# A change to a kernel

A Trainium2 kernel in Tile. Each change is traced through the code before it is run; then its result is given, and at the end why.

## The inputs

From the reference program:

~~~python
kernel_name = 'mk_conv_seq_d2_conv_nhwc96_6575f0'
~~~

The reference program's inputs, by name, type and shape:

~~~text
x: float32 [4, 128, 96, 96]
L0_conv_g_w: float32 [64, 128]
L0_conv_g_b: float32 [64]
L0_conv_theta_w: float32 [64, 128]
L0_conv_theta_b: float32 [64]
L0_conv_phi_w: float32 [64, 128]
L0_conv_phi_b: float32 [64]
L0_conv_W_w: float32 [128, 64]
L0_conv_W_b: float32 [128]
L0_conv_bn_gamma: float32 [128]
L0_conv_bn_beta: float32 [128]
L0_conv_bn_mean: float32 [128]
L0_conv_bn_var: float32 [128]
L1_conv_g_w: float32 [64, 128]
L1_conv_g_b: float32 [64]
L1_conv_theta_w: float32 [64, 128]
L1_conv_theta_b: float32 [64]
L1_conv_phi_w: float32 [64, 128]
L1_conv_phi_b: float32 [64]
L1_conv_W_w: float32 [128, 64]
L1_conv_W_b: float32 [128]
L1_conv_bn_gamma: float32 [128]
L1_conv_bn_beta: float32 [128]
L1_conv_bn_mean: float32 [128]
L1_conv_bn_var: float32 [128]
~~~

## The kernel

This version passes the check below. Parts that the changes do not touch are left out, as marked.

~~~python
from contextlib import ExitStack
import concourse.bass as bass
import concourse.tile as tile
from concourse import mybir
from concourse.bass import ts
from concourse.masks import make_identity
from concourse._compat import with_exitstack
F32 = mybir.dt.float32
I32 = mybir.dt.int32
AF = mybir.ActivationFunctionType
ALU = mybir.AluOpType
AX = mybir.AxisListType
PSUM = bass.MemoryType.PSUM
P = 128
B, C, CI, H, W = 4, 128, 64, 96, 96
HW = H * W
NK = (H // 2) * (W // 2)
QT = 512
NQ = HW // QT
KT = 128
NKT = NK // KT
GT = 6
CC = 4 * W
MC = 384
NMC = NK // MC
BN_EPS = 1e-5
PARAMS = ["g_w", "g_b", "theta_w", "theta_b", "phi_w", "phi_b", "W_w", "W_b",
          "bn_gamma", "bn_beta", "bn_mean", "bn_var"]
PT = 2 * QT
NP = HW // PT
KB = 2
NB = NKT // KB
FIRST = 7
NU = 4
UB = 3
UN = 4 * W
UK = UN // 4
TB = NKT // 2
STEPS = (8, 9, 11, 12, 14, 17, 20, 23)
THETAS = 6
ALONE = (1, 10)
LOADS = (4, 12)
STORE = 3
DRAIN = 15
MIX = 22
FOLDS = (8, 9, 11, 12, 15), (17, 18, 20, 21, 24)
HALVES = (11, 1)
SOON = 8
NORM, PROJECT = (1, 11), (3, 13)
PREPARE = (1, 4, 10)
SQ = 32
EXPS = 5
WARM = (5, 3)
CYCLE = 2 * NB
ORDER = ((0, 0), (1, 0), (0, 1), (2, 0), (1, 1), (3, 0), (2, 1), (3, 1))
# ... lines 56 to 62 stand in the diff
    nc = tc.nc
    const = ctx.enter_context(tc.tile_pool(name="const", bufs=1))
    prep = ctx.enter_context(tc.tile_pool(name="prep", bufs=1))
    xp = ctx.enter_context(tc.tile_pool(name="xp", bufs=3))
    kvp = ctx.enter_context(tc.tile_pool(name="kvp", bufs=2))
    work = ctx.enter_context(tc.tile_pool(name="work", bufs=2))
    rowp = ctx.enter_context(
        tc.tile_pool(name="rowp", bufs=2, space=bass.MemoryType.DRAM)
    )
    ps_sc = ctx.enter_context(tc.tile_pool(name="ps_sc", bufs=2, space=PSUM))
    ps_av = ctx.enter_context(tc.tile_pool(name="ps_av", bufs=1, space=PSUM))
    ps_misc = ctx.enter_context(tc.tile_pool(name="ps_misc", bufs=2, space=PSUM))
    engines = {mybir.EngineType.PE, mybir.EngineType.DVE, mybir.EngineType.Activation,
               mybir.EngineType.SP, mybir.EngineType.Pool}
    ctx.enter_context(tc.manual_schedule(engines=engines))
    ident = const.tile([P, P], F32, name="ident")
    make_identity(nc, ident)
    eps = const.tile([P, 1], F32, name="eps")
    nc.vector.memset(eps, BN_EPS)
    nshift = const.tile([P, 1], F32, name="nshift")
    nc.vector.memset(nshift, -SHIFT)
    ones = const.tile([P, CI], F32, name="ones")
    nc.vector.memset(ones, 1.0)
    extra = len(ORDER) * NP + 1
    notes = const.tile([P, extra + 2, 2], F32, name="notes")
    nc.vector.memset(notes, 0.0)
    square_rows = const.tile([SQ, P], F32, name="square_rows")
    stage = const.tile([P, NK], F32, name="stage")
    pooled = const.tile([P, UB * UK], F32, name="pooled")
    pooled_g = const.tile([P, 2, UB * UK], F32, name="pooled_g")
    sums = [const.tile([P, 2, UN], F32, name=f"sums_{i}") for i in range(2)]
    parts = const.tile([P, SQ], F32, name="parts")
    nc.vector.memset(parts, 1.0)
    limits = const.tile([P, 2], F32, name="limits")
    for i, limit in enumerate((SUM_MAX, 1.0 / SUM_MIN)):
        nc.vector.memset(limits[:, i : i + 1], limit)
    def new_x(b):
        return xp.tile([C, HW], F32, tag="x", name=f"x_{b}")
    third, used = new_x(2), [5 * HW // 6]
    def slice_of(n):
        used[0] += n
        return third[:, used[0] - n : used[0]]
    def load_part(b, xt, i, n):
        src = x[b].rearrange("c h w -> c (h w)")
        nc.sync.dma_start(out=xt[:, ts(i, HW // n)], in_=src[:, ts(i, HW // n)])
# ... lines 108 to 112 left out
    def as_row(src):
        return src.rearrange("(o c) -> o c", o=1)
    def transposed(src, rows, cols, name, ps=None):
        if ps is None:
            ps = ps_misc.tile([P, QT], F32, tag="misc", name=f"{name}_ps")
        nc.tensor.transpose(ps[:cols, :rows], src, ident[:rows, :rows])
        t = const.tile([cols, rows], F32, name=name)
        nc.vector.tensor_copy(t, ps[:cols, :rows])
        return t
    def turned(dst, src):
        squares = [(i, j) for i in range(src.shape[0] // SQ) for j in range(src.shape[1] // SQ)]
        def step(some):
            for i, j in some:
                nc.vector.transpose(dst[ts(j, SQ), ts(i, SQ)], src[ts(i, SQ), ts(j, SQ)])
        return [lambda n=n: step(squares[n : n + 4]) for n in range(0, len(squares), 4)]
    class Layer:
        def __init__(self, l, p):
            self.l, self.p, self.col = l, p, {}
        def load_gphi(self, engines):
            self.gphi_nat = prep.tile([2 * CI, C], F32, tag="gphi_nat", name=f"gphi_nat_{self.l}")
            for i, key in enumerate(("g", "phi")):
# ... lines 134 to 137 left out
        def load_W(self, engine):
            self.W_nat = slice_of(CI)
            engine.dma_start(out=self.W_nat, in_=self.p["W_w"])
            self.g_b = slice_of(CI)
# ... lines 142 to 147 left out
        def make_scale(self):
            self.W_bn = slice_of(CI)
# ... lines 150 to 152 left out
            nc.vector.tensor_scalar(self.W_bn, self.W_nat, self.inv, None, ALU.mult)
# ... lines 154 to 156 left out
        def steps_mixed(self):
# ... lines 158 to 162 left out
            def crossed():
                nc.scalar.copy(m[low, 3, :], theta[high])
                nc.scalar.copy(m[high, 1:3, :], w[low].rearrange("p (i c) -> p i c", i=2))
                nc.scalar.copy(m[high, 5, :], theta[low])
# ... lines 167 to 172 left out
                sub(m[high, 0, :], w[high, g], m[high, 1, :])
            def upper():
                for i in (1, 2):
                    sub(m[high, i, :], m[high, i, :], w[high, phi])
                sub(m[high, 3, :], w[high, g], w[high, phi])
                sub(m[high, 4, :], w[high, g], theta[high])
                sub(m[high, 5, :], m[high, 5, :], theta[high])
            def crossed_again():
                nc.scalar.copy(m[high, 6, :], m[low, 6, :])
                nc.scalar.copy(m[low, 0, :], m[high, 0, :])
            def last():
                add(m[high, 6, :], m[high, 6, :], w[high, phi])
            return [crossed, lower, upper, crossed_again, last]
        def steps_theta(self):
            self.theta = const.tile([C, CI], F32, name=f"thetaT_{self.l}")
            return turned(self.theta, self.theta_nat)
        def steps_W(self):
            W = self.W = const.tile([2 * CI, C], F32, name=f"WT_{self.l}")
            both = lambda: nc.scalar.copy(W[CI:, :], W[:CI, :])
            return [self.make_scale] + turned_later(W[:CI, :], self) + [both, self.make_shift]
        def make_shift(self):
            nc.vector.tensor_mul(self.g_b, self.g_b, self.W_bn)
            through = prep.tile([C, 1], F32, name=f"through_{self.l}")
            nc.vector.tensor_reduce(through, self.g_b, AX.X, ALU.add)
            shift = const.tile([C, 1], F32, name=f"shift_{self.l}")
            nc.vector.tensor_sub(shift, self.col["W_b"], self.col["bn_mean"])
            nc.vector.scalar_tensor_tensor(
                shift, shift, self.inv, self.col["bn_beta"], op0=ALU.mult, op1=ALU.add
            )
            nc.vector.tensor_add(shift, shift, through)
            self.shift = shift
        def split_shift(self):
            self.upper, self.lower = (
                const.tile([C, 1], F32, name=f"shift_{self.l}_{i}") for i in range(2)
            )
            for i, both in enumerate((self.upper, self.lower)):
                for h in range(2):
                    nc.scalar.copy(both[ts(h, CI), :], self.shift[ts(i, CI), :])
    def turned_later(dst, layer):
        made = []
        def step(n):
            if not made:
                made.extend(turned(dst, layer.W_bn))
            made[n]()
# ... lines 217 to 225 stand in the diff
        def own(self, l):
            return ts(l, CI), ts(1 - l, CI)
        def left(self, l):
            return ws[l].W[ts(l, CI), :CI]
        def right(self, l):
            return ws[l].W[ts(l, CI), CI:]
        def squares(self, l):
# ... lines 233 to 243 stand in the diff
                    ps[ts(h, CI), :], lhsT=ones[:CI, :], rhs=self.total[:CI, :],
                    start=True, stop=True,
                )
            nc.vector.reciprocal(self.alpha, ps)
# ... lines 248 to 320 stand in the diff
                self.square, rest, big, rest, op0=ALU.mult, op1=ALU.mult
            )
            nc.vector.tensor_reduce(self.total[:, :1], self.square, AX.X, ALU.add)
            nc.vector.tensor_scalar(
                notes[:, extra, :1], self.total[:, :1], self.own_alpha,
                SUM_MAX / RESIDUAL / big, ALU.mult, ALU.mult,
            )
        def note_growth(self):
            for l, w in enumerate(ws):
                nc.vector.tensor_tensor(self.square, w.B, w.B, op=ALU.mult)
                nc.vector.tensor_reduce(self.total[:, :1], self.square, AX.X, ALU.add)
                nc.vector.tensor_scalar(
# ... lines 333 to 351 stand in the diff
            rows = prep.tile([SQ, C], F32, name=f"rows_{name}")
        nc.vector.memset(rows, 0.0)
        for i, (w, key) in enumerate(wanted):
            n = w.p[key].shape[0]
            engine.dma_start(
                out=rows[i : i + 1, :].rearrange("o (h n) -> o h n", n=n),
                in_=as_row(w.p[key]).unsqueeze(1).to_broadcast([1, C // n, n]),
            )
        def make():
            cols = const.tile([C, SQ], F32, name=f"cols_{name}")
            for step in turned(cols, rows):
                step()
            for i, (w, key) in enumerate(wanted):
                w.col[key] = cols[:, i : i + 1]
        return make
    def two_banks(name):
        return [ps_misc.tile([P, QT], F32, tag="misc", name=f"{name}_{i}") for i in range(2)]
    def crosswise(part, take):
        def half(step):
            for c in range(2):
                for i in range(2):
                    out, lhsT, rhs = part(i, ts(i ^ step, CI), c)
                    nc.tensor.matmul(out, lhsT=lhsT, rhs=rhs, start=step == 0, stop=step == 1)
        return (lambda: half(0)), (lambda: half(1)), take
    class Block:
        def __init__(self, xt, w, store, name):
            self.xt, self.w, self.store, self.name = xt, w, store, name
            self.whole, self.gphi = False, stage
        def begin_keys(self):
            name = self.name
            self.phi = kvp.tile([P, NK], F32, tag="phi", name=f"phi_{name}")
            self.gT = kvp.tile([P, NKT, CI], F32, tag="gT", name=f"gT_{name}")
            self.centre = kvp.tile([P, 1], F32, tag="centre", name=f"centre_{name}")
            if not self.whole:
                self.thetas = rowp.tile([P, HW // 2], F32, tag="thetas", name=f"thetas_{name}")
        def keys_of(self, k, c, h):
            if self.whole:
                return self.phi[ts(h, CI), ts(2 * k + c, CI)]
            plane = h if k < TB else 1 - h
            return self.planes()[ts(h, CI), plane, ts(2 * (k % TB) + c, CI)]
        def planes(self):
            return self.phi.rearrange("p (i n) -> p i n", i=2)
        def chunk(self, k, rows):
            first, height, left, width = ((0, 8, 0, 64), (8, 8, 0, 64), (0, 16, 64, 32))[k % 3]
            first += k // 3 * 16
            pixels = self.xt[rows, :].rearrange("p (h w) -> p h w", w=W)
            return pixels[:, first : first + height, left : left + width]
# ... lines 399 to 406 left out
        def products(self, k, ps, upper=True, lower=True):
# ... lines 408 to 410 left out
            cols = slice(0 if upper else QT // 2, QT if lower else QT // 2)
            for c in range(2):
                nc.tensor.matmul(
                    ps[ts(c, CI), cols], lhsT=self.w.gphi[:, ts(c, CI)],
                    rhs=pixels[:, some, :], start=True, stop=True,
                )
        def banks(self, j):
            name = f"gphi_ps_{self.name}_{j}"
# ... lines 419 to 425 left out
        def pooled(self, j):
            pss = self.banks(j)
            for step in (self.products, self.pool):
                for i in range(2):
                    step(j * KB + i, pss[i])
# ... lines 431 to 440 left out
        def chunks(self, j):
            pss = two_banks(f"gphi_ps_{self.name}_{j}")
# ... lines 443 to 447 left out
            def take():
                for i in range(2):
                    self.pool(j * KB + i, pss[i])
            return crosswise(part, take)
        def centring(self, n):
            centre, gphi = self.centre, self.gphi
            nc.vector.tensor_reduce(centre[CI:, :], gphi[CI:, : n * KT], AX.X, ALU.add)
            nc.vector.tensor_scalar(
                centre[CI:, :], centre[CI:, :], -1.0 / (n * KT), None, ALU.mult
            )
        def centred(self, keys):
            nc.scalar.activation(
                self.phi[CI:, keys], self.gphi[CI:, keys], AF.Identity, bias=self.centre[CI:, :]
            )
        def copied(self, keys):
            nc.scalar.copy(self.phi[:CI, keys], self.phi[CI:, keys])
# ... lines 464 to 466 left out
        def square(self, i, k):
# ... lines 468 to 473 left out
    class Unit:
        def __init__(self, blk, u):
            self.blk, self.u, self.name = blk, u, f"{blk.name}_{u}"
            self.s = stage.rearrange("p (i n) -> p i n", n=UN)
            self.half = sums[1][:CI, :, : UN // 2]
            self.steps = (
# ... lines 480 to 489 left out
        def build(self):
            low, high = slice(0, CI), slice(CI, P)
            one, two = sums
            def load(dst, src):
                return lambda: nc.sync.dma_start(out=dst(), in_=src())
            def add(dst, src):
                return lambda: nc.gpsimd.dma_start(out=dst(), in_=src(), accum_op=ALU.add)
# ... lines 497 to 500 left out
            return [
                (2, load(of(two, high), x(0, low))),
                (3, load(lambda: self.half, lambda: self.pixels(0, high)[:, :, UN // 2 :])),
# ... lines 504 to 517 left out
        def both(self, *some):
            self.pss = two_banks(f"unit_ps_{self.name}")
            self.A, self.B = (ps[:, :UN] for ps in self.pss)
            for c in range(2):
                for bank, (lhsT, rhs) in zip(self.pss, some):
                    nc.tensor.matmul(
                        bank[ts(c, CI), :UN], lhsT=lhsT, rhs=rhs[:, c, :], start=True, stop=True
# ... lines 525 to 537 left out
        def split_rest(self):
            self.part(self.mixed(slice(0, CI), 0), self.half, 1)
        def split_sum(self):
            for i in range(2):
                cols = ts(i, UN // 2)
                nc.scalar.copy(self.s[:, 5, cols], self.pss[i][:, cols])
        def second(self):
# ... lines 545 to 548 left out
            nc.scalar.copy(self.s[:, 4, :], self.A)
        def second_sum(self):
            nc.vector.tensor_add(self.s[:, 3, :], self.s[:, 4, :], self.B)
        def third(self):
# ... lines 553 to 556 left out
            nc.scalar.copy(self.s[:, 1, :], self.A)
        def third_sum(self):
            nc.vector.tensor_add(self.s[:, 5, :], self.s[:, 5, :], self.A)
            nc.vector.tensor_sub(self.s[:, 2, :], self.s[:, 1, :], self.B)
            nc.vector.tensor_add(self.s[:, 3, :], self.s[:, 3, :], self.s[:, 2, :])
        def fourth(self):
# ... lines 563 to 567 left out
            nc.scalar.copy(self.s[:, 0, :], self.A)
        def fourth_sum(self):
            nc.vector.tensor_add(self.s[:, 1, :], self.s[:, 1, :], self.A)
            nc.vector.tensor_add(self.s[:, 5, :], self.s[:, 0, :], self.B)
# ... lines 572 to 576 left out
        def fifth_sum(self):
            nc.vector.tensor_sub(self.s[:, 1, :], self.s[:, 1, :], self.A)
            nc.vector.tensor_sub(self.s[:, 2, :], self.B, self.s[:, 2, :])
            nc.vector.tensor_sub(self.s[:, 0, :], self.s[:, 0, :], self.B)
# ... lines 581 to 586 left out
        def sixth_sum(self):
            bias = self.blk.w.col["theta_b"]
            nc.vector.tensor_add(self.s[:, 2, :], self.s[:, 2, :], self.B)
            nc.vector.scalar_tensor_tensor(
                self.s[:, 3, :], self.A, bias, self.s[:, 1, :], op0=ALU.add, op1=ALU.subtract
            )
            nc.vector.tensor_sub(self.s[:, 4, :], self.s[:, 4, :], self.A)
# ... lines 594 to 601 left out
        def seventh_sum(self):
            bias = self.blk.w.col["theta_b"]
            for i, ps in ((1, self.B), (4, self.A)):
# ... lines 605 to 611 left out
        def eighth_sum(self):
            nc.vector.tensor_sub(self.s[:, 4, :], self.s[:, 4, :], self.A)
            nc.vector.tensor_sub(self.s[:, 0, :], self.s[:, 0, :], self.A)
            nc.vector.tensor_add(self.s[:, 0, :], self.s[:, 0, :], self.B)
# ... lines 616 to 618 left out
        def pool(self, side, j, i):
            to = pooled if side else pooled_g[:, self.u % 2, :]
            nc.vector.tensor_reduce(
                to[:, ts(j, UK)].rearrange("p (h w) -> p h w", w=W // 2),
# ... lines 623 to 626 left out
        def pools(self):
# ... lines 628 to 631 left out
            ] + (
                [(23, lambda: self.square(0)), (24, lambda: self.square(1))] if self.u % 2 else []
            ) + ([(23, self.centring), (26, self.spread)] if self.u == 0 else [(24, self.spread)])
        def centring(self):
            centre = self.blk.centre
            nc.vector.tensor_reduce(centre[:CI, :], pooled[:CI, :], AX.X, ALU.add)
            nc.vector.tensor_scalar(
                centre[:CI, :], centre[:CI, :], -1.0 / (UB * UK), None, ALU.mult
            )
        def spread(self):
            src = pooled.rearrange("p (b k) -> p b k", k=32)
            planes = self.blk.planes().rearrange("p i (t k) -> p i t k", k=KT)
            if self.u == 0:
                nc.scalar.copy(self.blk.centre[CI:, :], self.blk.centre[:CI, :])
            dst = planes[:, :, :, ts(self.u, 32)]
            nc.scalar.activation(dst[:, 0], src, AF.Identity, bias=self.blk.centre)
            for h in range(2):
                nc.scalar.copy(dst[ts(1 - h, CI), 1], dst[ts(h, CI), 0])
# ... lines 650 to 658 left out
        def take_mix(self):
            self.mixed_g = stage[:, 2 * UN : 2 * UN + 2 * UB * UK]
            for side in range(2):
                nc.scalar.copy(
                    self.mixed_g[:, ts(side, UB * UK)], self.pss[side][:, : UB * UK]
                )
        def square(self, c):
            src = self.mixed_g[ts(c, CI), :].rearrange("p (b k) -> p b k", k=32)
            for i in range(CI // 32):
                nc.vector.transpose(
                    self.blk.gT[ts(self.u - 1 + c, 32), :, ts(i, 32)], src[ts(i, 32)]
                )
    class Pair:
        def __init__(self, blk, p, number):
            self.blk, self.p, self.number = blk, p, number
            self.name = f"{blk.name}_{p}"
            self.es = {}
            self.last = number == len(ORDER) * NP - 1
            self.folded = not blk.whole and number < late
        def weights(self, h, c):
            rows = ts(h, CI)
            if self.blk.whole:
                return self.blk.w.W[rows, ts(c, CI)]
            return self.blk.w.B[rows, :] if c else ident[rows, rows]
        def runs(self, full):
            if self.blk.whole:
# ... lines 685 to 695 left out
        def theta_alone(self):
# ... lines 697 to 705 left out
            def take():
                self.take_theta(pss[0])
                nc.vector.tensor_add(self.th, self.th, pss[1])
            return make, take
        def take_theta(self, ps):
            if self.number == 2:
                self.th = slice_of(QT)
            else:
                self.th = work.tile([P, QT], F32, tag="theta", name=f"theta_{self.name}", bufs=2)
            nc.scalar.activation(self.th, ps, AF.Identity, bias=self.blk.w.col["theta_b"])
        def scores(self, k, rowwise=False):
            ps = ps_sc.tile([P, PT], F32, tag="sc", name=f"sc_{self.name}_{k}")
# ... lines 718 to 723 left out
            e = work.tile([P, PT], F32, tag="exp", name=f"exp_{self.name}_{k}", bufs=EXPS)
# ... lines 725 to 733 left out
        def values(self, k):
# ... lines 735 to 744 left out
            if k == NKT - 1 and not self.last:
                self.halves = work.tile([P, PT], F32, tag="halves", name=f"halves_{self.name}")
                nc.scalar.copy(self.halves, self.av)
        def last_denominators(self):
            n = QT // 2
            self.rc = self.sum[:, :QT]
            own, other = self.rc[:, :n], self.rc[:, n:]
            den = ps_sc.tile([P, PT], F32, tag="sc", name="den_last_ps")[:, :n]
            for part in (self.sum, self.es[NKT - 1]):
                for i in range(2):
                    for h in range(2):
                        nc.tensor.matmul(
                            den[ts(2 * h + i, SQ), :], lhsT=ones[:, :SQ],
# ... lines 758 to 760 left out
            for k in range(n // P):
                nc.vector.reciprocal(own[:, ts(k, P)], den[:, ts(k, P)])
            nc.vector.tensor_reduce(notes[:, self.number, :1], den, AX.X, ALU.add)
            for k in range(n // P):
                cols = ts(k, P)
                nc.scalar.activation(
                    other[:, cols], own[:, cols], AF.Identity,
                    accum_out=notes[:, self.number + k, 1:],
                )
                for h in range(2):
                    even, odd = (slice(q * SQ, (q + 1) * SQ) for q in (2 * h, 2 * h + 1))
                    nc.scalar.copy(other[even, cols], own[odd, cols])
                    nc.gpsimd.tensor_copy(own[odd, cols], own[even, cols])
        def folds(self):
# ... lines 775 to 800 left out
            def turn():
                turned, m = self.turned[:, :n], n // SQ
                nc.vector.transpose(turned, folded())
                nc.vector.tensor_reduce(
                    parts[:, :m], turned.rearrange("p (b k) -> p b k", k=SQ), AX.X, ALU.add
                )
                both = work.tile([P, 2, SQ], F32, tag="both", name=f"both_{self.name}", bufs=1)
                nc.vector.transpose(both[:, 0, :], parts)
                nc.vector.reciprocal(both[:, 1, :], both[:, 0, :])
                nc.vector.tensor_reduce(notes[:, self.number, :], both, AX.X, ALU.add)
                self.rc = self.halves[:, QT:]
                row = rowp.tile([2, QT], F32, tag="row", name=f"row_{self.name}")
# ... lines 813 to 825 left out
        def turn(self, h):
# ... lines 827 to 831 left out
            nc.vector.tensor_reduce(
                parts[:, ts(h, QT // SQ)],
                self.turned.rearrange("p (b k) -> p b k", k=SQ), AX.X, ALU.add,
            )
        def invert(self):
            four = square_rows.rearrange("p (k q) -> p k q", q=SQ)
            both = work.tile([P, 2, SQ], F32, tag="both", name=f"both_{self.name}", bufs=1)[:SQ]
            for k in range(P // SQ):
                nc.vector.transpose(four[:, k, :], parts[ts(k, SQ), :])
            nc.vector.tensor_reduce(
                both[:, 0, :], four.rearrange("p k q -> p q k"), AX.X, ALU.add
            )
            nc.vector.reciprocal(both[:, 1, :], both[:, 0, :])
            nc.vector.tensor_reduce(notes[:SQ, self.number, :], both, AX.X, ALU.add)
# ... lines 846 to 863 left out
        def multiply(self):
            self.pss = two_banks(f"W_ps_{self.name}")
            n = QT // 2
            if self.folded:
                for c in range(2):
                    for h in range(2):
                        nc.tensor.matmul(
                            self.pss[h][ts(c, CI), :n], lhsT=self.blk.w.B[ts(h, CI), :],
# ... lines 872 to 880 left out
        def add_top(self):
            here, top = self.runs(self.blk.xt), self.halves[:, QT:]
            nc.scalar.activation(top, self.y, AF.Identity, bias=self.blk.w.upper)
# ... lines 884 to 887 left out
        def add(self):
            here = self.runs(self.blk.xt)
            w, n = self.blk.w, QT // 2
            if self.folded:
                for h in range(2):
                    nc.scalar.activation(
                        self.y[:, ts(h, n)], self.pss[h][:, :n], AF.Identity, bias=w.lower
# ... lines 895 to 901 left out
            elif self.number < late:
                for h in range(2):
                    nc.scalar.activation(
                        self.halves[:, ts(h, QT)], self.pss[h], AF.Identity,
# ... lines 906 to 921 left out
        def finish(self, check, result):
# ... lines 923 to 935 left out
            nc.tensor.matmul(
                pss[1][1][:, :n], lhsT=ident, rhs=part(self.blk.xt, 1)[:, 1, :],
# ... lines 938 to 950 left out
            for i in range(2):
                here = part(self.blk.xt, i)
                for h in range(2):
                    dst, ps = here[:, h, :], pss[i][h][:, :n]
                    if i and h:
                        nc.scalar.activation(dst, ps, AF.Identity, bias=self.blk.w.shift)
# ... lines 957 to 961 left out
    def thetas(both):
        pss = two_banks(f"theta_ps_{both[0].name}")
# ... lines 964 to 969 left out
        def take():
            for i in range(2):
                both[i].take_theta(pss[i])
        return crosswise(part, take)
    ws = [Layer(l, p) for l, p in enumerate(layers)]
    ws[0].load_gphi((nc.scalar, nc.sync))
    xs = {0: load_x(0, 12)}
    ws[0].load_theta(nc.scalar)
    first_cols = columns(
        [(ws[0], "theta_b"), (ws[0], "bn_var"), (ws[1], "bn_var")], "first", nc.scalar,
# ... lines 980 to 982 left out
    rest = ("bn_gamma", "bn_beta", "bn_mean", "W_b")
    other_cols = columns(
        [(w, key) for w in ws for key in rest] + [(ws[1], "theta_b")], "other", nc.sync
    )
    for w in ws:
        w.load_W(nc.sync)
    blocks = []
    for b, l in ORDER:
        store = out[b].rearrange("c h w -> c (h w)") if l else None
        blocks.append(Block(None, ws[l], store, f"{b}_{l}"))
    def set_x(n):
        blocks[n].xt = xs[ORDER[n][0]]
    def begin(n):
        blocks[n].begin_keys()
    late = len(blocks) * NP - 2
    blocks[0].whole = True
    pairs = [Pair(blk, p, n * NP + p) for n, blk in enumerate(blocks) for p in range(NP)]
    total = len(pairs) * NB
    warm = ps_av.tile([P, PT], F32, tag="av", name="warm_ps")
    def busy(n):
        for i in range(n):
            nc.tensor.matmul(warm[:, :P], lhsT=ident, rhs=ident, start=True, stop=True)
    set_x(0)
    begin(0)
    b0 = blocks[0]
    busy(WARM[0])
    ws[0].make_gphi()
    for step in ws[0].steps_theta():
        step()
# ... lines 1012 to 1015 left out
    for j in range(1, FIRST):
# ... lines 1017 to 1029 left out
        for i, k in {2: [(0, 0)], 3: [(0, 1)], 4: [(0, 2)], 5: [(0, 3)], 6: [(1, 0), (1, 1)]}.get(j, []):
            b0.square(i, k)
        if j == 1:
            for w in ws:
# ... lines 1034 to 1036 left out
    after = {8: [other_cols]}
    def then(t, step):
        after[t] = after.get(t, []) + [step]
    fold = Fold()
# ... lines 1041 to 1045 left out
    def parts_of(w, what, times):
        for i, t in enumerate(times):
            then(t, lambda i=i: part(w, what, i))
    for i, step in enumerate(ws[0].steps_mixed()):
        then(3 + i, step)
    parts_of(ws[0], "W", (9, 9, 10, 12, 17))
    parts_of(ws[1], "W", (9, 10, 11, 13, 28))
    then(9, lambda: ws[1].load_gphi((nc.sync, nc.sync)))
    then(9, lambda: ws[1].load_theta(nc.sync))
    for l in range(2):
        then(12 + l, lambda l=l: fold.squares(l))
        then(38 + l, ws[l].split_shift)
    slow = [CYCLE + i // len(PREPARE) * CYCLE + PREPARE[i % len(PREPARE)] for i in range(11)]
    parts_of(ws[1], "gphi", slow[:4])
    parts_of(ws[1], "theta", slow[4:6])
    parts_of(ws[1], "mixed", slow[6:])
    keys = {3 * j: (0, FIRST + j) for j in range(NB - FIRST)}
    squares = {0: [(1, 2)], 1: [(1, 3)], 5: [(2, k) for k in range(4)]}
    stages, tails, mixes, units = {}, {}, {}, {}
    def later(t, step):
        tails.setdefault(t, []).append(step)
    for n in range(1, len(blocks)):
        first = (n - 1) * NP * NB // CYCLE * CYCLE
        later(first, lambda n=n: set_x(n))
        later(first + STEPS[3], lambda n=n: begin(n))
        for u in range(NU):
            unit, cycle = Unit(blocks[n], u), first + u * CYCLE
            units[n, u] = unit
            for i, t in enumerate(STEPS):
                assert cycle + t not in stages
                stages[cycle + t] = (unit, i)
            for i, step in unit.build() + unit.pools():
                later(cycle + i, step)
    for n in range(1, len(blocks)):
        for u in (1, 3):
            mixes[(n - 1) * NP * NB // CYCLE * CYCLE + u * CYCLE + MIX] = (n, u)
    loads = {
        2 * CYCLE + 7 + (i + i // 5) // 2 * CYCLE + i % 2 * 7: (2, i) for i in range(6)
    } | {
        14 * CYCLE + 14 + (i + 1) // 2 * CYCLE - i % 2 * 7: (3, i) for i in range(6)
    }
    ends = {
        1: (1,), total - 3: (NKT - 8,), total - 2: (NKT - 7,), total - 1: (NKT - 6, NKT - 5),
        total: range(NKT - 4, NKT),
    }
    def is_free(t):
        q, s = 2 * (t // CYCLE), t % CYCLE
        return not (
            t in stages or t in mixes or t in keys or t - 1 in keys or t in (THETAS, THETAS + 1)
# ... lines 1095 to 1108 stand in the diff
    for t in range(total + 1):
        q, s = 2 * (t // CYCLE), t % CYCLE
        even, odd = pairs[q : q + 2] if t < total else (None, None)
        first, second, take = None, *pending
        pending = (None, None)
        if t == 1:
            first = lambda: pairs[0].values(0)
        unit, stage_of = stages.get(t, (None, None))
        assert unit is None or (t not in keys and second is None)
        if t in keys:
            n, i = keys[t]
            first, *pending = blocks[n].chunks(i)
        elif unit:
            first, take = unit.steps[stage_of]
            second = unit.split_rest if stage_of == 0 else None
        elif t in mixes:
            second, take = units[mixes[t]].mix, units[mixes[t]].take_mix
        elif t == THETAS:
            first, *pending = thetas(pairs[1:3])
        elif 0 < q < NP - 1 and s in ALONE:
            second, take = pairs[q + 1 + ALONE.index(s)].theta_alone()
        elif t == total - 1:
            second, take = even.multiply, even.add
        elif gone and s in PROJECT:
            pair = gone[PROJECT.index(s)]
            second, take = pair.multiply, pair.add
# ... lines 1135 to 1140 stand in the diff
            if s == 0 and q:
                gone = pairs[q - 2 : q]
            if s == 0 and q < late:
                for pair, at in zip((even, odd), FOLDS):
                    for i, step in zip(at, pair.folds()):
                        later(t + i, step)
            for i, at in enumerate(LOADS):
                if s == at and NP - 1 <= q < len(pairs) - 1 - i:
                    pairs[q + 1 + i].load_theta()
            if q == late and s == DRAIN:
                nc.gpsimd.drain()
            if t in loads:
                b, i = loads[t]
                if i == 0:
                    xs[b] = third if b == 2 else new_x(b)
                load_part(b, xs[b], i, 6)
        for i in range(KB):
            if t < total:
                pairs[now].scores(j * KB + i, rowwise=stage_of == 0 and i == 1)
            if i == 0 and first:
                first()
        if second:
            second()
        for i in range(KB):
            if t < total:
                pairs[now].add_up(j * KB + i)
            if i == (stage_of == 0) and take:
                take()
        if t < 2:
            b0.batch(FIRST - 2 + t)
        if t - 2 in keys and t < NB:
            b0.batch(keys[t - 2][1])
        if t:
            before, j = divmod(t - 1, NB)
            for k in ends.get(t, range(j * KB, (j + 1) * KB)):
                pairs[before].values(k)
        if t < total:
            for i, pair in enumerate(gone):
                if s == NORM[i]:
                    pair.normalise()
                if s == NORM[i] + 1 and pair.folded:
                    pair.add_top()
            for i, pair in enumerate((even, gone[1] if gone else None)):
                if pair is None:
# ... lines 1185 to 1194 left out
        if closes.get(t):
            closes[t]()
        if t == total - 1:
            odd.last_denominators()
        for i, k in squares.get(t, []):
            b0.square(i, k)
        for step in tails.pop(t, []):
            step()
        for step in after.pop(t, []):
            step()
    assert not after and not tails
    good = const.tile([P, 2], F32, name="good")
    def check():
        ps = ps_sc.tile([P, PT], F32, tag="sc", name="good_ps")[:1, :1]
        nc.vector.tensor_reduce(good, notes.rearrange("p n w -> p w n"), AX.X, ALU.add)
        nc.vector.tensor_tensor(good, good, limits, op=ALU.is_le)
        for i in range(2):
            nc.tensor.matmul(
                ps, lhsT=ones[:, :1], rhs=good[:, i : i + 1], start=i == 0, stop=i == 1
# ... lines 1214 to 1219 left out
def general_blocks(ctx: ExitStack, tc: tile.TileContext, x: bass.AP, layers, out: bass.AP):
    nc = tc.nc
    const = ctx.enter_context(tc.tile_pool(name="const", bufs=1))
    prep = ctx.enter_context(tc.tile_pool(name="prep", bufs=2))
# ... lines 1224 to 1226 left out
    work = ctx.enter_context(tc.tile_pool(name="work", bufs=3))
# ... lines 1228 to 1231 left out
    ident = const.tile([P, P], F32, name="ident")
    make_identity(nc, ident)
    eps = const.tile([P, 1], F32, name="eps")
    nc.vector.memset(eps, BN_EPS)
    def load_x(b):
        xt = xp.tile([C, HW], F32, tag="x", name=f"x_{b}")
        src = x[b].rearrange("c h w -> c (h w)")
        n = 6
        for i in range(n):
            nc.gpsimd.dma_start(out=xt[:, ts(i, HW // n)], in_=src[:, ts(i, HW // n)])
        return xt
    def as_column(src):
        return src.rearrange("(c o) -> c o", o=1)
    def column(src, name):
        t = const.tile([src.shape[0], 1], F32, name=name)
        nc.gpsimd.dma_start(out=t, in_=as_column(src))
        return t
    def transposed(src, rows, cols, name):
        ps = ps_misc.tile([P, QT], F32, tag="misc", name=f"{name}_ps")
        nc.tensor.transpose(ps[:cols, :rows], src, ident[:rows, :rows])
        t = const.tile([cols, rows], F32, name=name)
        nc.vector.tensor_copy(t, ps[:cols, :rows])
        return t
    def load_layer(l, p):
        w = {}
        for name, pair in (("theta", ("theta", "theta")), ("gphi", ("g", "phi"))):
            nat = prep.tile([2 * CI, C], F32, tag="wnat", name=f"{name}_nat_{l}")
            bias = const.tile([2 * CI, 1], F32, name=f"{name}_b_{l}")
            for i, key in enumerate(pair):
# ... lines 1261 to 1276 left out
        nc.vector.scalar_tensor_tensor(shift, shift, inv, beta, op0=ALU.mult, op1=ALU.add)
# ... lines 1278 to 1280 left out
        W_bn = prep.tile([C, CI], F32, tag="Wbn", name=f"W_bn_{l}")
        nc.vector.tensor_scalar(W_bn, W_nat, inv, None, ALU.mult)
        w["W"] = transposed(W_bn, C, CI, f"WT_{l}")
        return w
    def keys_and_values(xt, w, name):
# ... lines 1286 to 1290 left out
        def pooled(r):
            ps = ps_sc.tile([P, QT], F32, tag="sc", name=f"gphi_ps_{name}_{r}")
# ... lines 1293 to 1295 left out
            full = work.tile([P, CC], F32, tag="full", name=f"full_{name}_{r}")
            nc.scalar.activation(full, ps[:, :CC], AF.Identity, bias=w["gphi_b"])
            half = work.tile([P, CC // 2], F32, tag="half", name=f"half_{name}_{r}")
            fv = full.rearrange("p (n d) -> p n d", d=2)
            nc.vector.tensor_max(half, fv[:, :, 0], fv[:, :, 1])
            hv = half.rearrange("p (h d w) -> p h d w", d=2, w=W // 2)
# ... lines 1302 to 1306 left out
        def spread(i):
            keys = ts(i, GT * KT)
            nc.scalar.copy(phi1[:CI, keys], gphi[CI:, keys])
            ps = ps_max.tile([P, QT], F32, tag="mx", name=f"gT_ps_{name}_{i}")
            for j in range(GT):
                nc.tensor.transpose(
                    ps[:, ts(j, CI)], gphi[:CI, ts(i * GT + j, KT)], ident[:CI, :CI]
# ... lines 1314 to 1318 left out
        per = GT * KT * 4 // CC
# ... lines 1320 to 1325 left out
    def stage1(xt, w, phis, name):
# ... lines 1327 to 1329 left out
        def theta():
            ps = ps_misc.tile([P, QT], F32, tag="misc", name=f"theta_ps_{name}")
            nc.tensor.matmul(ps, lhsT=w["theta"], rhs=xt, start=True, stop=True)
            nc.scalar.activation(th, ps, AF.Identity, bias=w["theta_b"])
        def pair(a, c):
            pss = []
            for h in range(2):
                ps = ps_max.tile([P, QT], F32, tag="mx", name=f"max_ps_{name}_{a}_{c + h}")
# ... lines 1338 to 1345 left out
            for h in range(2):
                nc.vector.tensor_reduce(
                    mx[:, a, c + h : c + h + 1], pss[h][:, :MC], AX.X, ALU.max
                )
        def negmax():
            nc.vector.tensor_reduce(nm, mx, AX.X, ALU.max, negate=True)
        def row():
            ps = ps_misc.tile([P, QT], F32, tag="misc", name=f"m_ps_{name}")
            for a in range(QT // P):
                nc.tensor.transpose(ps[:1, ts(a, P)], nm[:, a : a + 1], ident)
            nc.scalar.copy(th[CI : CI + 1, :], ps[:1, :])
        steps = {0: theta}
        n = 2
        for a in range(QT // P):
            for c in range(0, NMC, 2):
                steps[n] = lambda a=a, c=c: pair(a, c)
                n += 1
        steps[n] = negmax
        steps[n + 2] = row
        return th, steps
    def finish(av, xt, w, dst, store, name):
# ... lines 1367 to 1380 left out
        steps = {i: (lambda i=i: recip(i)) for i in range(QT // P)}
        steps[QT // P] = norm
        steps[QT // P + 2] = project
        return steps
    def run(steps):
        for s in sorted(steps):
            steps[s]()
    def stage2(th, phi1, gT, hooks, name):
        av = ps_av.tile([P, QT], F32, tag="av", name=f"av_{name}")
        es = {}
        def scores(k):
            ps = ps_sc.tile([P, QT], F32, tag="sc", name=f"sc_{name}_{k}")
# ... lines 1393 to 1395 left out
            e = work.tile([P, QT], F32, tag="exp", name=f"exp_{name}_{k}", bufs=4)
# ... lines 1397 to 1399 left out
        for k in range(NKT):
            if k + 1 < NKT:
                scores(k + 1)
            for steps in hooks:
                if k in steps:
                    steps[k]()
            nc.tensor.matmul(
                av, lhsT=gT[:, k, :], rhs=es.pop(k), start=(k == 0), stop=(k == NKT - 1)
            )
        return av
    def block(xt, w, yt, store, name):
        gphi, phi1, gT = keys_and_values(xt, w, name)
        phis = (phi1, gphi)
        th, first = stage1(xt[:, ts(0, QT)], w, phis, f"{name}_0")
        run(first)
        ending = {}
        for i in range(NQ):
            tag = f"{name}_{i}"
            hooks = [ending]
            nxt = None
            if i + 1 < NQ:
                nxt, steps = stage1(xt[:, ts(i + 1, QT)], w, phis, f"{name}_{i + 1}")
                hooks.append(steps)
            av = stage2(th, phi1, gT, hooks, tag)
            if yt is not None:
                dst, to = yt[:, ts(i, QT)], None
            else:
                dst = work.tile([C, QT], F32, tag="out", name=f"out_{tag}")
                to = store[:, ts(i, QT)]
            ending = finish(av, xt[:, ts(i, QT)], w, dst, to, tag)
# ... lines 1430 to 1432 left out
    ws = [load_layer(l, p) for l, p in enumerate(layers)]
    for b in range(B):
        nxt = load_x(b + 1) if b + 1 < B else None
        yt = yp.tile([C, HW], F32, tag="y1", name=f"y1_{b}")
        block(xt, ws[0], yt, None, f"{b}_0")
        block(yt, ws[1], None, out[b].rearrange("c h w -> c (h w)"), f"{b}_1")
# ... lines 1439 to 1447 left out
_OUTS = [((B, C, H, W), "float32")]
def kernel(**inputs):
# ... lines 1450 to 1461 left out
    for i, (shape, dtype) in enumerate(_OUTS):
# ... lines 1463 to 1470 left out
~~~

## The check

Each version is built for the chip and then run in the instruction-level simulator with its race detector on. The run must end, and the outputs must be finite and agree with the reference within bounds. A version can fail by a data race, a semaphore race, a deadlock, NaN or inf, wrong values, a read of memory that it has not written, or a refusal by the build. The simulator fills memory that was never written with NaN and refuses most reads of bytes that still belong to an earlier tile. Tile gives a tile its slot at its first write; tiles of one tag take their slots in the order in which the code first writes them, while other ready work may be reordered; a deadlock over slots is found when the kernel is built. The race detector takes semaphore waits and drains, with what follows from them, as order. Queue order serves between TensorE's matmuls and transposes, except in the row-tile case below; on another engine it does not order a compute instruction's write after an earlier compute instruction's read, whatever the distance. It also counts as data races, when nothing orders them, two engines on one PSUM bank and 32-partition quadrant, reads included; two matmuls from different row tiles of one tiling mode into one bank and quadrant; and two Pool instructions in which different Q7 cores both read or both write the same 16 partitions, the cores being counted from each operand's start partition. A wait on an engine's compute instruction covers its earlier compute instructions. Most reads of SBUF or PSUM bytes last written under another tensor's name are refused, padding included.

## Change 1, to the kernel above

~~~diff
--- before.py
+++ after.py
@@ -56,7 +56,7 @@
 SHIFT = 35.0
 SUM_MIN, SUM_MAX = 1e-20, 1e30
 NEWTON, NEWTON_LOW = 14, 2.0**-20
-NEWTONS = (16, 18, 22, 25, 34, 36, 43, 52, 54, 58, 61, 70, 72, 79, 82, 88, 90)
+NEWTONS = (16, 18, 22, 25, 34, 36, 43, 52, 54, 58, 61, 70, 72, 79, 82, 88, 90, 94)
 RESIDUAL, GROWTH = 4e-12, 16384.0
 @with_exitstack
 def shifted_blocks(ctx: ExitStack, tc: tile.TileContext, x: bass.AP, layers, out: bass.AP, flag):
@@ -217,9 +217,12 @@
         return [lambda n=n: step(n) for n in range(2)]
     class Fold:
         def __init__(self):
-            self.X = [slice_of(CI) for _ in range(2)]
-            self.V, self.rest, self.square = (slice_of(CI) for _ in range(3))
-            self.B = [slice_of(CI) for _ in range(2)]
+            self.X, self.B = (
+                slice_of(2 * CI).rearrange("p (l c) -> p l c", l=2) for _ in range(2)
+            )
+            self.V, self.rest, self.square, self.eye = (slice_of(CI) for _ in range(4))
+            for h in range(2):
+                nc.scalar.copy(self.eye[ts(h, CI), :], ident[ts(h, CI), ts(h, CI)])
             self.alpha, self.own_alpha, self.total = slice_of(2), slice_of(1), slice_of(2)
             for l, w in enumerate(ws):
                 w.B = const.tile([P, CI], F32, name=f"BT_{l}")
@@ -233,11 +236,10 @@
             A = ws[l].W_bn[:CI, :]
             nc.vector.tensor_tensor(self.square[:CI, :], A, A, op=ALU.mult)
             nc.vector.tensor_reduce(self.total[:CI, l : l + 1], self.square[:CI, :], AX.X, ALU.add)
-            nc.scalar.copy(self.X[l][ts(1 - l, CI), :], A)
+            nc.scalar.copy(self.X[ts(1 - l, CI), l, :], A)
         def begin(self, name):
             self.pss = two_banks(f"fold_ps_{name}")
         def scale(self):
-            self.begin("scale")
             ps = self.pss[0][:, :2]
             for h in range(2):
                 nc.tensor.matmul(
@@ -248,73 +250,65 @@
         def init(self):
             for l in range(2):
                 own, other = self.own(l)
-                for rows, src in ((own, self.left(l)), (other, self.X[l][other, :])):
+                for rows, src in ((own, self.left(l)), (other, self.X[other, l, :])):
                     nc.scalar.activation(
-                        self.X[l][rows, :], src, AF.Identity, scale=self.alpha[rows, l : l + 1]
+                        self.X[rows, l, :], src, AF.Identity, scale=self.alpha[rows, l : l + 1]
                     )
                 nc.scalar.copy(self.own_alpha[own, :], self.alpha[own, l : l + 1])
-        def half(self, k):
+        def half(self):
+            ps = self.pss[1][:, ts(1, CI)]
+            for l in range(2):
+                own, other = self.own(l)
+                nc.tensor.matmul(
+                    ps[other, :], lhsT=self.left(l), rhs=self.X[own, l, :], start=True, stop=True
+                )
+            nc.scalar.activation(self.V, ps, AF.Identity, scale=-0.5)
+            nc.vector.tensor_add(self.V, self.V, self.eye)
+        def whole(self, c):
             def step():
-                self.begin(f"half_{k}")
-                for l in range(2):
-                    own, other = self.own(l)
-                    nc.tensor.matmul(
-                        self.pss[l][other, :CI], lhsT=self.left(l), rhs=self.X[l][own, :],
-                        start=True, stop=True,
-                    )
-                for l in range(2):
-                    own, other = self.own(l)
-                    nc.vector.scalar_tensor_tensor(
-                        self.V[other, :], self.pss[l][other, :CI], -0.5, ident[other, other],
-                        op0=ALU.mult, op1=ALU.add,
-                    )
-            return step
-        def whole(self, k, c):
-            def step():
-                self.begin(f"whole_{k}")
-                cols = ts(1, CI)
                 for first in range(2):
                     for l in range(2):
                         own, other = self.own(l)
-                        Xt, V = self.X[l][other, :], self.V[other, :]
+                        Xt, V = self.X[other, l, :], self.V[other, :]
                         rows, lhsT, rhs = ((own, Xt, V), (other, V, Xt))[first]
                         nc.tensor.matmul(
-                            self.pss[1 - l][rows, cols], lhsT=lhsT, rhs=rhs, start=True, stop=True
+                            self.pss[1 - l][rows, :CI], lhsT=lhsT, rhs=rhs, start=True, stop=True
                         )
                 for l in range(2):
                     nc.scalar.activation(
-                        self.X[l], self.pss[1 - l][:, cols], AF.Identity, scale=2.0 * c
+                        self.X[:, l, :], self.pss[1 - l][:, :CI], AF.Identity, scale=2.0 * c
                     )
             return step
-        def product(self, name, rhs, take):
-            def step():
-                self.begin(name)
-                for l in range(2):
-                    own = ts(l, CI)
-                    nc.tensor.matmul(
-                        self.pss[l][:CI, :CI], lhsT=self.X[l][own, :], rhs=rhs(l),
-                        start=True, stop=True,
-                    )
-                for l in range(2):
-                    take(l, self.pss[l][:CI, :CI])
-            return step
+        def product(self, rhs, to):
+            pss = [self.pss[1 - l][:CI, ts(1, CI)] for l in range(2)]
+            for l in range(2):
+                nc.tensor.matmul(
+                    pss[l], lhsT=self.X[ts(l, CI), l, :], rhs=rhs(l),
+                    start=True, stop=True,
+                )
+            for l in range(2):
+                nc.scalar.copy(to[:, l, :], pss[l])
+        def first(self):
+            self.product(self.right, self.B[:CI])
         def residual(self):
-            self.begin("residual")
-            cols = ts(1, CI)
+            ps = self.pss[0][:, :CI]
             for l, w in enumerate(ws):
                 nc.tensor.matmul(
-                    self.pss[l][ts(l, CI), cols], lhsT=w.W_bn[:CI, :], rhs=self.B[l][:CI, :],
+                    ps[ts(l, CI), :], lhsT=w.W_bn[:CI, :], rhs=self.B[:CI, l, :],
                     start=True, stop=True,
                 )
+            nc.scalar.activation(self.rest, ps, AF.Identity, scale=-1.0)
             for l in range(2):
                 own = ts(l, CI)
-                nc.vector.tensor_sub(self.rest[own, :], self.right(l), self.pss[l][own, cols])
-        def first(self, l, ps):
-            nc.scalar.copy(self.B[l][:CI, :], ps)
-        def mended(self, l, ps):
-            nc.vector.tensor_add(self.B[l][:CI, :], self.B[l][:CI, :], ps)
-            for h in range(2):
-                nc.scalar.copy(ws[l].B[ts(h, CI), :], self.B[l][:CI, :])
+                nc.vector.tensor_add(self.rest[own, :], self.rest[own, :], self.right(l))
+        def mended(self):
+            more = self.X[:CI]
+            self.product(lambda l: self.rest[ts(l, CI), :], more)
+            nc.vector.tensor_add(self.B[:CI], self.B[:CI], more)
+        def keep(self):
+            for l, w in enumerate(ws):
+                for h in range(2):
+                    nc.scalar.copy(w.B[ts(h, CI), :], self.B[:CI, l, :])
         def note(self):
             rest, big = self.rest, 2.0**40
             nc.vector.scalar_tensor_tensor(
@@ -333,19 +327,15 @@
                     notes[:, extra + l, 1:], self.total[:, :1], 1.0 / SUM_MIN / GROWTH, None, ALU.mult
                 )
         def steps(self):
-            low, todo = NEWTON_LOW, []
+            low, todo = NEWTON_LOW, [self.half]
             for k in range(NEWTON):
                 c = 2.0 / (1.0 + low * (2.0 - low))
                 low *= c * (2.0 - low)
-                todo += [self.half(k), self.whole(k, c)]
-            rest = lambda l: self.rest[ts(l, CI), :]
-            todo += [self.product("first", self.right, self.first), self.residual]
-            todo += [self.product("mended", rest, self.mended), self.residual]
-            return todo
+                todo += [self.whole(c), self.half if k + 1 < NEWTON else self.first]
+            return todo + [self.residual, None, self.mended, self.keep, self.residual]
         def together(self):
-            self.begin("together")
             nc.tensor.matmul(
-                self.pss[0][:1, :1], lhsT=ones[:, :1], rhs=ones[:, :1], start=True, stop=True
+                self.pss[1][:1, :1], lhsT=ones[:, :1], rhs=ones[:, :1], start=True, stop=True
             )
     def columns(wanted, name, engine, rows=None):
         if rows is None:
@@ -1095,14 +1085,11 @@
             or (0 < q < NP - 1 and s in ALONE) or (q and s in PROJECT)
         )
     firsts, closes = {15: fold.scale}, {15: fold.init}
-    todo = [None] + fold.steps()
+    todo = [None] + fold.steps() + [fold.together]
     for t in NEWTONS:
         assert is_free(t) and t not in firsts
-        firsts[t], closes[t] = todo.pop(0), todo.pop(0) if todo else None
+        firsts[t], closes[t] = todo.pop(0), todo.pop(0)
     assert not todo and t < (NP + 2) * NB + 3
-    while not is_free(t + 1):
-        t += 1
-    firsts[t + 1] = fold.together
     then(t + 2, fold.note)
     then(t + 3, fold.note_growth)
     gone, pending = [], (None, None)
@@ -1135,6 +1122,7 @@
             later(t + STORE, pair.put)
         if t in firsts:
             assert first is None and second is None
+            fold.begin(t)
             first = firsts[t]
         if t < total:
             now, j = divmod(t, NB)
~~~

### Trace

1. The hunks, in order.
- `NEWTONS` gains time 94: 18 entries.
- `Fold.__init__`: `X` and `B` become two `[128, 2, 64]` views of `slice_of(128)`; a new slice `eye` of `third` is filled by two ScalarE copies from `ident`.
- `squares`, `init`: `X[l][rows]` becomes `X[rows, l]`.
- `scale`, `together`: their `begin` goes; `together` moves to `pss[1]`.
- `half`: both matmuls write `pss[1]`, columns 64:128; ScalarE evacuates into `V`, VectorE adds `eye`.
- `whole`: columns 0:64, no `begin`.
- `product`, `first`, `residual`, `mended`, `keep`: rewritten; both `residual` matmuls write `pss[0]`; `mended` uses `X[:CI]` as scratch.
- `steps` and the schedule: new pairing; `fold.begin(t)` once per step, two tiles of tag `misc` in `ps_misc` (bufs=2).

2. The list. `steps()` has 1 + 2·14 + 5 = 34 entries; with the leading `None` and trailing `together`, 36 = 2·18, so every `pop` succeeds and `assert not todo` holds. Pairs (first, close): t=16 (None, half); t=18 (whole0, half); through the 14th entry, t=79, (whole12, half); t=82 (whole13, first); t=88 (residual, None); t=90 (mended, keep); t=94 (residual, together).

3. The asserts for t=94. NK = 2304, NKT = 18, NB = 9, CYCLE = 18, NP = 9. The bound is (9+2)·9+3 = 102 > 94. q = 10, s = 4. Stages lie at offsets 8, 9, 11, 12, 14, 17, 20, 23 of a cycle, that is s in {8, 9, 11, 12, 14, 17, 2, 5}; `mixes` at s = 22 − 18 = 4, for u in (1, 3). For n=1, `first` = 0: times 40 and 76. For n=2, `first` = 81 // 18 · 18 = 72: times 72+18+22 = 112 and 148. `PROJECT` is (3, 13), and `ALONE` needs q < 8. So 94 is free, and `note` at 96 and `note_growth` at 97 follow it.

4. Slots. Each step now takes two `misc` tiles, where a step of `NEWTONS` with a first and a close took four. At t=15 `scale` writes only `pss[0]`, as before. At t=16 `begin` makes two tiles and only `pss[1]` is written. A slot is given at first write, so the unwritten tile holds none. Does a Fold tile stay open while other `misc` tiles are made? At these times `second` is None by the assert. A pending `take` would belong to t−1, and `is_free` excludes `t - 1 in keys` and `THETAS + 1`. Between `first()` and `closes[t]()` the printed lines call `scores` (`ps_sc`), `add_up`, `values`, `normalise` and `add_top`. Lines 1185 to 1194 are left out. No slot cycle appears in the printed lines.

5. Space. Old slices in `__init__`: 128 + 192 + 128 + 5; new: 256 + 256 + 5, 64 columns more. `used` starts at 7680, leaving 1536. Printed uses: `load_W` 2·128, `W_bn` 2·64, Fold 517, `take_theta` 512, total 1413 ≤ 1536. Lines 142 to 152 are left out; 123 columns remain for them. `eye` is written under the name `x_2` at `Fold()`, before the first read at t=16. The load that overwrites this sixth is i=5 at 36+7+54+7 = 104, after 97.

6. `half`, the PE tiles. For l=0, `own` = 0:64 and `other` = 64:128. `lhsT=self.left(0)` is `W[0:64, :64]` and `rhs=self.X[own, 0, :]` also starts at partition 0: row tile 0, output partitions 64:128, quadrants 2 and 3. For l=1 the operands start at partition 64: row tile 64, output partitions 0:64, quadrants 0 and 1. Both now write one bank, `pss[1]`, from different row tiles. Is that the counted race? It needs the same bank and quadrant; these two quadrant sets are disjoint, so the pair itself is clear. The Trainium skill, "PSUM — Partial Sum Buffer", quotes AWS against different row tiles in one bank at once, and its measurement of the error is for one bank and quadrant.

7. `whole` followed by `half` in the same tiles. In `whole`, both `Xt` and `V` start at `other`. l=0: row tile 64, into `pss[1]`, partitions 0:64 then 64:128. l=1: row tile 0, into `pss[0]`. Each bank sees one row tile. Then `half` l=0, row tile 0, writes `pss[1]` quadrants 2 and 3, which `whole` wrote from row tile 64. Is there an order? That matmul reads `X[0:64, 0, :]`, written by `nc.scalar.activation(self.X[:, 0, :], self.pss[1][:, :CI], ...)`, which waits on the last matmul into `pss[1]`. The chain matmul, ScalarE, matmul is made of semaphore waits. `half` l=1 is row tile 64, the same as `whole` there, and reads `X[64:128, 1, :]` from the second activation; a wait on it covers the first, so the ScalarE read of `pss[1]` has ended.

8. `first` at t=82. `pss[0]` of `product` is `self.pss[1][:64, 64:128]`, with `lhsT=X[0:64, 0, :]`: row tile 0 into quadrants 0 and 1, which `whole` wrote from row tile 64. The operand comes from the activation that read that bank, so it is ordered. l=1 writes `self.pss[0]` from row tile 64 and reads `X[64:128, 1, :]`, written by the activation that read `pss[0]`: the same chain closes it. The copies fill `B[:64, l, :]`, the only part read later.

9. `residual`. Both matmuls have operands at partition 0 and write partitions 0:64 and 64:128 of `pss[0]`, each with `start=True, stop=True`. All of `ps` = `[:, :64]` is written before ScalarE reads it. `rest = −ps + right(l)` equals the old subtraction. `tensor_add(self.rest[own], self.rest[own], self.right(l))` has both SBUF inputs starting at `ts(l, CI)`, one quadrant.

10. `mended`, `keep`, `together`. The copies overwrite `X[0:64, l, :]`. Matmul l=0 reads `X[0:64, 0]` before the copy that depends on it; matmul l=1 reads `X[64:128, 1]`, which is not overwritten. `X` is not read after t=90 except by the add, whose inputs both start at partition 0. `keep` reads `B` after that add and writes `w.B` at t=90, as early as before; the first folded `multiply` belongs to pair 9 (q=8), gone from t=90, projected at s=13, t=103. `together` writes a fresh `pss[1]`, one element, start and stop set.

11. Values. `V[other] = −0.5·ps + ident[other, other]`; `eye[h]` is `ident[h, h]`, so `V` is unchanged up to nothing more than the same rounding. A `start=True` of `half` clears bits of the bank, not data, and no group accumulates. The order half, whole ×14, first, residual, mended, residual is as before, with `c` computed alike. The `eye` copies read `ident` on ScalarE after `make_identity`, a plain dependency.

12. No fault was found in the printed lines. The riskiest new accesses are the matmuls of `half` into `pss[1]`: against each other they are closed by disjoint quadrants (`ps[other, :]`), against `whole` by `rhs=self.X[own, l, :]`, which depends on the activation that read the bank. The remaining doubt is the 123-column margin in `third` and the left-out lines of step 4. The forecast is a pass.

Verdict before the run: it passes the check (chance of passing: 77 in 100).

### Result

The version passed the check.

## Why change 1 passed

A near version failed with a data race:

~~~text
PsumBankConflict: PSUM bank conflict (core 0): PE WRITE(fold_ps_18_0_957) and the earlier PE WRITE(fold_ps_18_0_957) both use PSUM bank 6, partitions 64-95, and nothing orders them: the earlier instruction is PE instruction #379 and engine PE is only synchronized with PE instructions through #361. PSUM collision: two Tensor Engine matmuls from different row tiles (stationary operands at SBUF partitions 0 and 64, tiling mode 64x64) write the same PSUM bank quadrant (partitions 64-127 and 64-127) without ordering. The PE array runs different row tiles of one tiling mode concurrently; on trn2 this is NRT error 1004 (PSUM_COLLISION) at 4 or more fp32 columns per matmul and silently wrong sums at [cut]
~~~

From that version to this one (the hunks that bear on the fault; 3 others are left out):

~~~diff
--- before.py
+++ after.py
@@ -267,5 +267,4 @@
         def whole(self, c):
             def step():
-                ps = self.pss[0][:, : 2 * CI]
                 for first in range(2):
                     for l in range(2):
~~~

The weak place is `whole`. Both `Xt` and `V` start at `other`, so l=0 runs on row tile 64 and l=1 on row tile 0, and each l writes both partition halves. The check's rule, repeated in the message, counts two unordered matmuls from different row tiles of one tiling mode into one bank and quadrant as a race. The target `self.pss[1 - l][rows, :CI]` gives each l its own bank, so each bank sees one row tile and queue order serves.

The near version's `whole` held `ps = self.pss[0][:, : 2 * CI]`, one bank for both l; the matmul line that used `ps` is not printed. The message names `fold_ps_18_0_957`, the first `whole` at t=18. There (first=0, l=1) writes partitions 64:128 from row tile 0, and (first=1, l=0) writes them from row tile 64. Among the four matmuls of `whole`, that is the only pair matching "partitions 0 and 64" and "64-127 and 64-127". The rule goes by bank and quadrant; columns do not enter it.

`half` still puts two row tiles into `pss[1]`, on disjoint quadrants. The check accepts this. The Trainium skill, "PSUM — Partial Sum Buffer", quotes AWS against different row tiles in one bank at once and measures the error only per bank and quadrant, so the chip is not settled (not run).

The trace in hindsight. Step 7 decided it: "Each bank sees one row tile" is the property the near version lacked, and step 8 closed the same risk in `product`. Step 12 ranked `half` as the riskiest access; the near run points at `whole`.

Step 10 is false in "as early as before": the old list paired t=88 as (residual, mended), so `w.B` was written at 88 and is now written at 90. Both precede t=103, so the conclusion stands.

Step 5 misstates the gap: lines 142 to 147 and 150 to 152 are left out, and 148 and 149 are printed. Step 12 is loose for l=1: `X[64:128, 1, :]` comes from the activation that read `pss[0]`, and it covers the read of `pss[1]` only as the later ScalarE instruction, as step 7 says. Steps 4 and 5 rested on left-out lines. The pass settles both doubts for this build: no slot cycle, and the slices fit in `third`. Step 6's same-bank pair in `half` stays open for the chip.

To carry over. When matmuls are packed into fewer PSUM tiles, list for each one its operands' start partition, its bank and its output quadrants. Two of one tiling mode with different start partitions that share bank and quadrant race if nothing orders them: separate banks, a semaphore chain or an explicit drain between them cures it; separate columns do not suffice.
